# A change to a kernel

A Trainium2 kernel in raw Bass. Each change is traced through the code before it is run; then its result is given, and at the end why.

## The inputs

From the reference program:

~~~python
kernel_name = 'mk_conv_attn_hybrid_d2_conv_nhwc1024_r4_ac42e3'
~~~

The reference program's inputs, by name, type and shape:

~~~text
x: float32 [16, 16, 16, 256]
L0_conv_t: float32 [16]
L0_conv_weights1: float32 [16, 16, 16, 2]
L0_conv_ke_weights: float32 [4, 8, 32]
L0_conv_ke_bias: float32 [1, 1, 32]
L1_attn_W_q: float32 [256, 256]
L1_attn_W_k: float32 [256, 256]
L1_attn_W_v: float32 [256, 256]
L1_attn_W_o: float32 [256, 256]
L1_ffn_router_w: float32 [256, 8]
L1_ffn_w_fc: float32 [8, 256, 1024]
L1_ffn_w_proj: float32 [8, 1024, 256]
~~~

## The kernel

This version passes the check below. Parts that the changes do not touch are left out, as marked.

~~~python
from contextlib import ExitStack
import numpy as np
import concourse.bass as bass
from concourse import mybir
F32 = mybir.dt.float32
BF16 = mybir.dt.bfloat16
F32R = mybir.dt.float32r
I32 = mybir.dt.int32
ALU = mybir.AluOpType
ACT = mybir.ActivationFunctionType
AX_X = mybir.AxisListType.X
P = 128
B, HT, WI, D = 16, 16, 16, 256
TOK = B * HT * WI
SEQ = HT * WI
NT = TOK // P
DH = D // P
MODES = 16
MC = 2 * MODES
NG = WI * MC // P
HEADS, MIDCH = 4, 32
CHUNKS = 4
CB = B // CHUNKS
CT = CB * DH
GN_EPS, LN_EPS = 1e-5, 1e-5
E, DFF = 8, 1024
FC = DFF // P
PICKS = 2
PAIRS = B // 2
EARLY_PAIRS = PAIRS - 2
PT = NT // PAIRS
WHERE = 64
GS = 256
GROUPS = (TOK * PICKS - E) // GS + E
ROW_W, ROW_ID = D, D + E
ROW = D + E + 1
REGION = TOK + GS
LATE = 3
LATE_BEHIND = 3, 5, 7
assert LATE_BEHIND[-1] < TOK // GS
IDLE_ROW = E * REGION
MASKED = -2.0 ** 100
MAGIC = 1.5 * 2.0 ** 23
TWO_PI = 2.0 * np.pi
PI_LOW = 3.1415925
def two_pi_parts():
    parts, rest = [], TWO_PI
    for _ in range(3):
        step = 2.0 ** (np.floor(np.log2(rest)) - 8)
        parts.append(float(np.floor(rest / step) * step))
        rest -= parts[-1]
    return parts + [float(np.float32(rest))]
TIME_PARTS = (P, P, 3, HT)
CONV_PARTS = (NG * WI * 2, NG * WI * 2, 3 * MC, DH * MC, P, 2)
ATTN_PARTS = (P, P, 2 * P, 2 * PT * E, DH * E)
def split(a, parts):
    ends = np.cumsum(parts)
    return [a[:, int(end - n):int(end)] for end, n in zip(ends, parts)]
def constants():
# ... lines 60 to 64 left out
    idft = np.stack([np.cos(angle.T) * weight, -np.sin(angle.T) * weight], axis=1).reshape(MC, D)
# ... lines 66 to 70 left out
    masks = np.tile(masks, (4, 1, 1))
# ... lines 72 to 76 left out
    angles = np.stack([np.tile(freqs, 2), np.repeat([1.0, 0.0], half), np.repeat([0.0, 1.0], half)], axis=1)
# ... lines 78 to 81 left out
    experts = np.stack([np.tile(E - np.arange(E), (P, PT, 1)), np.tile(REGION * np.arange(E), (P, PT, 1))], axis=1)
# ... lines 83 to 89 left out
def hybrid_block(nc, x_tok_d, x_ch_d, time_in_d, conv_in_d, w_in_d, attn_in_d, w_ffn_d, c_ident_d, c_idft_d, c_fill_d,
                 c_ids_d, c_numbers_d, out_d, slots_d):
    with ExitStack() as ctx:
        start = -(-nc.sbuf_base // 32) * 32
        ctx.enter_context(nc.sbuf_tensor("arena", [P, nc.sbuf_usable_end - start - 64], mybir.dt.uint8))
        filled = {}
        def place(area, name, shape, dt=F32):
            at = filled.setdefault(area, AREAS[area][0])
            size = -(-int(np.prod(shape[1:])) * 4 // 32) * 32
            assert at + size <= AREAS[area][1], (area, name)
            filled[area] = at + size
            return nc.alloc_sbuf_tensor_at(name, shape, dt, offset=start + at)
        EXPERT = (DH * DFF + FC * D) * 4
        SENT_BYTES = 6912
        end = (nc.sbuf_usable_end - start - 64) // 32 * 32
        weights_at = end - E * EXPERT
        AREAS = {
# ... lines 107 to 113 left out
        def at(name, shape, dt=F32):
            return place("attention", name, shape, dt)
        def cv(name, shape, dt=F32):
            return place("conv", name, shape, dt)
        def ff(name, shape, dt=F32):
            return place("ffn", name, shape, dt)
        def ps(name):
            return ctx.enter_context(nc.psum_tensor(name, [P, 512], F32))
        def sem(name):
            return ctx.enter_context(nc.semaphore(name))
# ... lines 124 to 129 left out
        add_id = place("always", "add_id", [P, 2], I32)
        xc = cv("xc", [P, DH, TOK])
        time_in = cv("time_in", [MIDCH, sum(TIME_PARTS)])
        temb_rw, temb_iw, angles, t_row = split(time_in[:, :], TIME_PARTS)
        conv_in = cv("conv_in", [P, sum(CONV_PARTS)])
        mixr_w, mixi_w, masks, dft, group, bias = split(conv_in[:, :], CONV_PARTS)
        mixr_w, mixi_w = (a.rearrange("p (g o c) -> p g o c", g=NG, o=WI) for a in (mixr_w, mixi_w))
        masks = masks.rearrange("p (n m) -> p n m", n=3)
        dft = dft.rearrange("p (h m) -> p h m", h=DH)
        idft = cv("idft", [MC, D])
        w_in = cv("w_in", [P, 4, DH, D])
        wq, wk, wv, wo_t = (w_in[:, n] for n in range(4))
        mix_r = cv("mix_r", [P, NG, WI, MODES, 2])
        mix_i = cv("mix_i", [P, NG, WI, MODES, 2])
        mix_abs = cv("mix_abs", [P, WI, MODES, 2])
        sq = cv("sq", [P, NG * WI, 2])
        wsq = cv("wsq", [P, NG * WI])
        wabs = cv("wabs", [P, NG * WI])
        wabs_sum = cv("wabs_sum", [P, WI])
        ang = cv("ang", [MIDCH, 4, HT])
        emb = cv("emb", [MIDCH, HT])
        temb = cv("temb", [P, 2, HT])
        tsq = cv("tsq", [P, 2, HT])
        tpow = cv("tpow", [P, HT])
        tabs = cv("tabs", [P, HT])
        inv = cv("inv", [P, NG * HT])
        gst = cv("gst", [P, CHUNKS, CT, 6])
        gmv = cv("gmv", [P, CHUNKS, CT, 2])
        ggm = cv("ggm", [P, CHUNKS, CT, 2])
        gsq = cv("gsq", [P, CHUNKS, CT])
        gvar = cv("gvar", [P, CHUNKS, CT])
        gsd = cv("gsd", [P, CHUNKS, CT])
        grs = cv("grs", [P, CHUNKS, CT])
        gnb = cv("gnb", [P, CHUNKS, CT])
        zr = at("zr", [P, NG, B, HT])
        zi = at("zi", [P, NG, B, HT])
        x = at("x", [P, NT, D])
        power = at("power", [P, 4])
        attn_in = at("attn_in", [P, sum(ATTN_PARTS)])
        ident_in, causal, counting, experts, router = split(attn_in[:, :], ATTN_PARTS)
        counting = counting.rearrange("p (n q) -> p n q", n=2)
        experts = experts.rearrange("p (n t e) -> p n t e", n=2, t=PT)
        router = router.rearrange("p (h e) -> p h e", h=DH)
        causal_16 = at("causal_16", [P, P], BF16)
        ident_16 = at("ident_16", [P, P], BF16)
        spec_parts = at("spec_parts", [3 * MC, SEQ], F32R)
        idft_parts = at("idft_parts", [3 * MC, D], F32R)
        ids = place("sent", "ids", [P, NT], I32)
        fill = place("sent", "fill", [P, 2, ROW])
        spec = at("spec", [MC, TOK])
        qk_w = at("qk_w", [P, DH, D])
        vo_w = at("vo_w", [P, DH, D])
        st = at("st", [P, 4, 6])
        mv = at("mv", [P, 4, 2])
        rs = at("rs", [P, 4])
        xn = at("xn", [P, 2, D])
        xn2 = at("xn2", [P, 2, D])
        xn2_kept = at("xn2_kept", [P, NT, D])
        row = [place("sent", f"row{n}", [P, 2, ROW]) for n in range(2)]
        xn_t = at("xn_t", [P, DH, SEQ])
        xn2_t = at("xn2_t", [P, DH, SEQ])
        g_t = at("g_t", [P, DH, SEQ])
        v_b = at("v_b", [P, 2, D])
        p_b = at("p_b", [P, 3 * P])
# ... lines 194 to 209 left out
        before = at("before", [P, PT, E])
# ... lines 211 to 230 left out
        y = ff("y", [P, 2, D])
        psT1, psT2, psG, psV, psS, psP, psO, psI = banks = [ps(n) for n in (
            "psT1", "psT2", "psG", "psV", "psS", "psP", "psO", "psI")]
        ld_emb, ld_qkvo, ld_conv, ld_attn, ld_ident, ld_idft = (
            sem(n) for n in ("ld_emb", "ld_qkvo", "ld_conv", "ld_attn", "ld_ident", "ld_idft"))
        ld_x = [sem("ld_x_first"), sem("ld_x_rest")]
        ld_xc = [sem(f"ld_xc{c}") for c in range(CHUNKS)]
        emb_step, emb_ready, sin_ready, temb_mm, temb_step, temb_ready = (
            sem(n) for n in ("emb_step", "emb_ready", "sin_ready", "temb_mm", "temb_step", "temb_ready"))
        mix_built, wabs_step, wabs_ready, norm_mm, inv_step, inv_ready = (
            sem(n) for n in ("mix_built", "wabs_step", "wabs_ready", "norm_mm", "inv_step", "inv_ready"))
        qkvo_mm, qkvo_ready = sem("qkvo_mm"), sem("qkvo_ready")
        gn_step, gn_stats, gn_mm, gn_var, gn_sd, gn_rs, gn_done, gn_done_dve = (
            sem(n) for n in ("gn_step", "gn_stats", "gn_mm", "gn_var", "gn_sd", "gn_rs", "gn_done", "gn_done_dve"))
        dft_mm, z_ready, mix_mm, spec_ready = (sem(n) for n in ("dft_mm", "z_ready", "mix_mm", "spec_ready"))
        idft_step, idft_ready = sem("idft_step"), sem("idft_ready")
        spec_upper, spec_upper_act, idft_mm, x1_ready, xn_ready = (
            sem(n) for n in ("spec_upper", "spec_upper_act", "idft_mm", "x1_ready", "xn_ready"))
        stats_ready, mv_ready, var_ready, rs_ready = (
            [sem(f"{n}{norm}") for norm in (1, 2)] for n in ("stats_ready", "mv_ready", "var_ready", "rs_ready"))
        t1_mm, xnt_ready, g_mm, gt_ready, v_mm, v_ready, s_mm = (
            sem(n) for n in ("t1_mm", "xnt_ready", "g_mm", "gt_ready", "v_mm", "v_ready", "s_mm"))
        mask_ready, nmax_ready, probs_ready, pt_mm, pt_ready, pv_mm, rinv_ready = (
            sem(n) for n in ("mask_ready", "nmax_ready", "probs_ready", "pt_mm", "pt_ready", "pv_mm", "rinv_ready"))
        x2_ready, xn2_ready, t2_mm, xn2t_ready, r_mm, logits_ready = (
            sem(n) for n in ("x2_ready", "xn2_ready", "t2_mm", "xn2t_ready", "r_mm", "logits_ready"))
        power_ready = sem("power_ready")
        ld_route, ld_numbers, row_ready, pick_step, ones_ready = (
            sem(n) for n in ("ld_route", "ld_numbers", "row_ready", "pick_step", "ones_ready"))
        pool_passed, dve_passed, sp_passed, act_passed = (
            sem(n) for n in ("pool_passed", "dve_passed", "sp_passed", "act_passed"))
        kept, top_step, gap_ready, ratio_ready, weights_ready, picked_ready, before_ready = (
            sem(n) for n in ("kept", "top_step", "gap_ready", "ratio_ready", "weights_ready", "picked_ready", "before_ready"))
        where_mm, where_read, slot_step, slot_ready, row_filled, x2_stored = (
            sem(n) for n in ("where_mm", "where_read", "slot_step", "slot_ready", "row_filled", "x2_stored"))
        scattered = [sem("scattered_even"), sem("scattered_odd")]
        spec_lower = sem("spec_lower")
        wabs_summed, exp_loaded = sem("wabs_summed"), sem("exp_loaded")
        need_step, slots_complete, late_ready = sem("need_step"), sem("slots_complete"), sem("late_ready")
        rows_ready = sem("rows_ready")
        counts_mm, plan_step, plan_ready, filled_up, idle_stored = (
            sem(n) for n in ("counts_mm", "plan_step", "plan_ready", "filled_up", "idle_stored"))
        ld_w = sem("ld_w")
        xg_loaded, xg_t_mm, x_hi_ready, x_lo_ready, meta_read, up_mm, gelu_done, h_hi_ready, h_ready = (
            sem(n) for n in ("xg_loaded", "xg_t_mm", "x_hi_ready", "x_lo_ready", "meta_read", "up_mm", "gelu_done", "h_hi_ready", "h_ready"))
        fc_hi_ready, fc_lo_ready, pj_hi_ready, pj_lo_ready, down_mm, y_ready, id_ready, y_added = (
            sem(n) for n in ("fc_hi_ready", "fc_lo_ready", "pj_hi_ready", "pj_lo_ready", "down_mm", "y_ready", "id_ready", "y_added"))
        def gn_tile(c, n):
            at = (c * CB + n // DH) * SEQ
            return xc[:, n % DH, at:at + SEQ]
        def on(b):
            return not isinstance(b, int) or 0 <= b < B
        def later(b):
            return not isinstance(b, int) or b > 0
        def weights_in(eng, e):
            if e:
                eng.wait_ge(ld_w, 16 * e)
            eng.dma_start(w_ffn[:, (e + LATE) % E, :], w_ffn_d[e]).then_inc(ld_w, 16)
        def slots_there(eng):
            for half in range(2):
                eng.wait_ge(scattered[half], SENT * PAIRS)
            eng.wait_ge(filled_up, 16 * E)
        def load_group(eng, g):
            at_row = eng.value_load(table[0:1, 1, bass.ds(g, 1)], min_val=0, max_val=IDLE_ROW)
            eng.dma_start(xg[:, :, :], slots_d[bass.ds(at_row, GS)].rearrange("(s p) r -> p s r", p=P)).then_inc(xg_loaded, 16)
        def after_attention(eng):
            eng.wait_ge(x2_stored, 16 * (B + 1))
            eng.wait_ge(row_filled, B)
            eng.wait_ge(counts_mm, 1)
            eng.wait_ge(plan_ready, 2)
            eng.wait_ge(late_ready, 1)
        SENT = 16 * 2 * PICKS
        NORM_TILES = slice(0, 2), slice(2, 4)
        def slots_of(j):
            return slot_last if isinstance(j, int) and j == PAIRS - 1 else slot
        def g_on(g):
            return not isinstance(g, int) or 0 <= g < GROUPS
        def run_groups(eng, body):
            body(0, 0)
            pairs = (GROUPS - 2) // 2
            with eng.Fori(0, pairs) as i:
                body(i * 2 + 1, 1)
                body(i * 2 + 2, 0)
            for g in range(1 + 2 * pairs, GROUPS):
                body(g, g % 2)
        def on_pair(j):
            return not isinstance(j, int) or 0 <= j < PAIRS
        def run_attention(eng, body):
            for k in range(-1, 5):
                body(k, k % 2, (k - 4) // 2)
            with eng.Fori(0, (B - 8) // 2) as i:
                body(i * 2 + 5, 1, i)
                body(i * 2 + 6, 0, i + 1)
            for k in range(B - 3, B + 5):
                body(k, k % 2, (k - 4) // 2)
        block = ctx.enter_context(nc.Block())
        @block.sync
        def _(sp):
# ... lines 329 to 336 left out
            sp.dma_start(ident[:, :], c_ident_d).then_inc(ld_ident, 16)
            sp.dma_start(idft[:, :], c_idft_d).then_inc(ld_idft, 16)
            for n, at in enumerate((slice(0, NT // 4), slice(NT // 4, NT))):
                sp.dma_start(x[:, at, :], x_tok_d.rearrange("(n p) d -> p n d", p=P)[:, at, :]).then_inc(ld_x[n], 16)
# ... lines 341 to 352 left out
            with sp.Fori(0, B) as b:
                sp.wait_ge(x2_ready, b * 2 + 2)
                sp.dma_start(out_d[bass.ds(b * SEQ, SEQ)].rearrange("(s p) d -> p s d", p=P),
                             x[:, bass.ds(b * 2, 2), :]).then_inc(x2_stored, 16)
            sp.wait_ge(plan_ready, 2)
            for e in range(E):
# ... lines 359 to 378 left out
        def _(pool):
            nc.gpsimd.memset(power[:, :], -0.5).then_inc(power_ready, 1)
            pool.wait_ge(power_ready, 1)
            pool.sem_inc(slots_complete, 1)
            pool.wait_ge(ld_conv, 16)
            for src, dst, m in ((mixr_w, mix_r, 0), (mixi_w, mix_i, 1)):
                for g in range(NG):
                    nc.gpsimd.tensor_tensor(
                        dst[:, g], src[:, g].unsqueeze(2).broadcast_to([P, WI, MODES, 2]),
                        masks[:, m].rearrange("p (a x c) -> p a x c", a=1, c=2).broadcast_to([P, WI, MODES, 2]),
                        ALU.mult).then_inc(mix_built, 1)
            pool.wait_ge(wabs_summed, 1)
            nc.gpsimd.tensor_tensor(
                mix_abs[:, :], wabs_sum[:, :].rearrange("p (o x c) -> p o x c", x=1, c=1).broadcast_to([P, WI, MODES, 2]),
                masks[:, 2].rearrange("p (a x c) -> p a x c", a=1, c=2).broadcast_to([P, WI, MODES, 2]),
                ALU.mult).then_inc(mix_built, 1)
            def gate():
                pool.sem_inc(pool_passed, 1)
            def rsqrt(b, norm):
                t = NORM_TILES[norm]
                pool.wait_ge(var_ready[norm], b + 1)
                nc.gpsimd.tensor_tensor(rs[:, t], rs[:, t], power[:, t], ALU.pow).then_inc(rs_ready[norm], 1)
            def split_spec(b):
                this = spec[:, bass.ds(b * SEQ, SEQ)]
                pool.wait_ge(idft_mm, b)
                gate()
                nc.gpsimd.tensor_copy(spec_parts[0:MC, :], this).then_inc(spec_upper, 1)
                pool.wait_ge(spec_upper, b + 1)
                gate()
                nc.gpsimd.tensor_tensor(spec_parts[2 * MC:, :], this, spec_parts[0:MC, :].bitcast(F32),
                                        ALU.subtract).then_inc(spec_lower, 1)
                pool.wait_ge(spec_lower, b + 1)
                gate()
            def scatter(b, half, j):
                pool.wait_ge(row_filled, b + 1)
                pool.wait_ge(weights_ready, j + 1)
                gate()
                tiles = slice(2 * half, 2 * half + 2)
                to = slots_of(j)
                nc.gpsimd.tensor_copy(row[half][:, :, ROW_W:ROW_W + E], weights[:, tiles, :]).then_inc(row_ready, 1)
                nc.gpsimd.tensor_copy(row[half][:, :, ROW_ID].bitcast(I32), ids[:, bass.ds(b * 2, 2)]).then_inc(row_ready, 1)
                pool.wait_ge(row_ready, b * 2 + 2)
                pool.wait_ge(slot_ready, j + 1)
                gate()
                for s in range(2):
                    t = 2 * half + s
                    for n in range(PICKS):
                        nc.gpsimd.indirect_dma_start(
                            slots_d, bass.IndirectOffsetOnAxis(ap=to[:, n, t:t + 1], axis=0), row[half][:, s, :],
                            None).then_inc(scattered[half], 16)
            def pool_slot(k, odd, j):
                if on(k + 1):
                    rsqrt(k + 1, 0)
                if on(k + 2):
                    split_spec(k + 2)
                if on(k - 1):
                    rsqrt(k - 1, 1)
                if on(k - 5):
                    scatter(k - 5, 0 if odd else 1, j if odd else j - 1)
            pool.wait_ge(ld_route, 16 * 2)
            run_attention(pool, pool_slot)
            def add(g):
                if later(g):
                    pool.wait_ge(y_added, g * 32)
                pool.wait_ge(meta_read, g * 2 + 2)
                gate()
                nc.gpsimd.tensor_copy(add_id[:, :], slot_id[:, bass.ds(g, 1), :]).then_inc(id_ready, 1)
                pool.wait_ge(y_ready, g * 2 + 2)
                pool.wait_ge(id_ready, g + 1)
                gate()
                for s in range(2):
                    nc.gpsimd.indirect_dma_start(
                        out_d, bass.IndirectOffsetOnAxis(ap=add_id[:, s:s + 1], axis=0), y[:, s, :], None,
                        compute_op=ALU.add).then_inc(y_added, 16)
            def proj_lower(g):
                e = pool.value_load(table[0:1, 0, bass.ds(g, 1)], min_val=0, max_val=E - 1)
                for a in range(2):
                    pool.wait_ge(pj_hi_ready, g * 2 + a + 1)
                    nc.gpsimd.tensor_tensor(
                        pj_lo[:, 4 * a:4 * a + 4, :],
                        w_ffn[:, bass.ds(e, 1), (2 + a) * DFF:(3 + a) * DFF].rearrange("p a (c d) -> p (a c) d", d=D),
                        pj_hi[:, 4 * a:4 * a + 4, :].bitcast(F32), ALU.subtract).then_inc(pj_lo_ready, 1)
            after_attention(pool)
            slots_there(pool)
# ... lines 463 to 471 left out
        def _(act):
# ... lines 473 to 488 left out
            for n, (w, bank) in enumerate(((qk_w, psS), (vo_w, psP))):
                act.wait_ge(qkvo_mm, n + 1)
                nc.scalar.activation(w[:, :, :], bank[:, :], ACT.Copy).then_inc(qkvo_ready, 1)
            def copy(out, src, done, **kw):
                nc.scalar.activation(out, src, ACT.Copy, **kw).then_inc(done, 1)
            def normed_in(b):
                act.wait_ge(t1_mm, b + 1)
                if later(b):
                    act.wait_ge(s_mm, b)
                copy(xn_t[:, :, :], psT1[:, :], xnt_ready)
            def keys_in(b):
                act.wait_ge(g_mm, b + 1)
                copy(g_t[:, :, :], psG[:, :], gt_ready, scale=float(D) ** -0.5)
            def router_in(b):
                act.wait_ge(t2_mm, b + 1)
                if later(b):
                    act.wait_ge(r_mm, b)
                copy(xn2_t[:, :, :], psT2[:, :], xn2t_ready)
            def keep(b):
                act.wait_ge(xn2_ready, b * 2 + 2)
                copy(xn2_kept[:, bass.ds(b * 2, 2), :], xn2[:, :, :], kept)
            def probs_out(b):
                act.wait_ge(pt_mm, b + 1)
                if later(b):
                    act.wait_ge(pv_mm, b)
                copy(p_t[:, :], psP[:, 0:3 * P], pt_ready)
            def values(b):
                act.wait_ge(v_mm, b + 1)
                if later(b):
                    act.wait_ge(pv_mm, b)
                copy(v_b[:, :, :], psV[:, :], v_ready)
            def pick_ratio(j):
                act.wait_ge(gap_ready, j + 1)
                if later(j):
                    act.wait_ge(weights_ready, j)
                nc.scalar.activation(ratio[:, :], gap[:, :], ACT.Exp).then_inc(ratio_ready, 1)
            def fill_row(b, half, j):
                act.wait_ge(kept, b + 1)
                if later(j):
                    act.wait_ge(scattered[half], j * SENT)
                copy(row[half][:, :, 0:D], xn2_kept[:, bass.ds(b * 2, 2), :], row_filled)
            def softmax(b):
                act.wait_ge(nmax_ready, b + 1)
                if later(b):
                    act.wait_ge(pt_mm, b)
                    act.wait_ge(rinv_ready, b)
                nc.scalar.activation(p_b[:, 0:P], psS[:, 0:P], ACT.Exp, bias=nmax[:, 0:1],
                                     accum_out=rsum[:, 0:1]).then_inc(probs_ready, 1)
                nc.scalar.activation(p_b[:, P:3 * P], psS[:, P:3 * P], ACT.Exp, bias=nmax[:, 1:2],
                                     accum_out=rsum[:, 1:2]).then_inc(probs_ready, 1)
            def upper_spec(b):
                act.wait_ge(idft_mm, b)
                copy(spec_parts[MC:2 * MC, :], spec[:, bass.ds(b * SEQ, SEQ)], spec_upper_act)
            def act_slot(k, odd, j):
                if odd and on_pair(j):
                    pick_ratio(j)
                if on(k):
                    normed_in(k)
                if on(k - 1):
                    softmax(k - 1)
                if on(k - 1):
                    probs_out(k - 1)
                if on(k - 2):
                    router_in(k - 2)
                if on(k):
                    keys_in(k)
                if on(k - 2):
                    keep(k - 2)
                if on(k + 2):
                    upper_spec(k + 2)
                if on(k):
                    values(k)
                if on(k - 5):
                    fill_row(k - 5, 0 if odd else 1, j if odd else j - 1)
            run_attention(act, act_slot)
            def expert_of(g):
                return act.value_load(table[0:1, 0, bass.ds(g, 1)], min_val=0, max_val=E - 1)
            def fc_upper(g, par):
                e = expert_of(g)
                landed = act.value_load(table[0:1, 2, bass.ds(g, 1)], min_val=16, max_val=16 * E)
                if not isinstance(g, int) or g > 1:
                    act.wait_ge(up_mm, g * 4 - 4)
                act.wait_ge(ld_w, landed)
                for a in range(DH):
                    copy(fc_hi[par][:, a, :], w_ffn[:, bass.ds(e, 1), a * DFF:(a + 1) * DFF].rearrange("p a f -> p (a f)"),
                         fc_hi_ready)
            def proj_upper(g, a):
                e = expert_of(g)
                if later(g):
                    act.wait_ge(down_mm, g * 2 + a - 1)
                copy(pj_hi[:, 4 * a:4 * a + 4, :],
                     w_ffn[:, bass.ds(e, 1), (2 + a) * DFF:(3 + a) * DFF].rearrange("p a (c d) -> p (a c) d", d=D),
                     pj_hi_ready)
            def x_upper(g):
                act.wait_ge(xg_t_mm, g + 1)
                if later(g):
                    act.wait_ge(up_mm, g * 4)
                copy(x_hi[:, :, :], psS[:, :], x_hi_ready)
            def gelu(g, c):
                act.wait_ge(up_mm, g * 4 + c + 1)
                if c >= 2 or later(g):
                    act.wait_ge(h_ready, g * 4 + c - 1)
                nc.scalar.activation(h[:, c % 2, :, :], banks[c][:, :], ACT.Gelu).then_inc(gelu_done, 1)
            def outputs(g):
                act.wait_ge(down_mm, g * 2 + 2)
                if later(g):
                    act.wait_ge(y_added, g * 32)
                for s, bank in enumerate((psP, psO)):
                    nc.scalar.activation(y[:, s, :], bank[:, 0:D], ACT.Copy,
                                         scale=slot_w[:, bass.ds(g, 1), s]).then_inc(y_ready, 1)
            def act_group(g, par):
                if g_on(g + 1):
# ... lines 601 to 632 left out
        def _(dve):
            steps = [0]
            def link(ins):
                steps[0] += 1
                ins.then_inc(emb_step, 1)
                dve.wait_ge(emb_step, steps[0])
            v = nc.vector
            def alone(s, value):
                dve.wait_ge(s, value)
                dve.sem_inc(dve_passed, 1)
# ... lines 643 to 668 left out
            def gn_link(ins):
                gn_steps[0] += 1
                ins.then_inc(gn_step, 1)
                dve.wait_ge(gn_step, gn_steps[0])
            def gn_statistics(c):
                dve.wait_ge(ld_xc[c], 16)
                for n in range(CT):
                    ins = v.bn_stats(gst[:, c, n, :], gn_tile(c, n))
                gn_link(ins)
            def gn_moments(c):
                for n in range(CT):
                    ins = v.bn_aggr(gmv[:, c, n, :], gst[:, c, n, :])
                gn_link(ins)
                mean, var = gmv[:, c, :, 0], gmv[:, c, :, 1]
                gn_link(v.tensor_tensor(gsq[:, c, :], mean, mean, ALU.mult))
                v.tensor_tensor(var, var, gsq[:, c, :], ALU.add).then_inc(gn_stats, 1)
            def gn_variance(c):
                dve.wait_ge(gn_mm, c + 1)
                gn_link(v.tensor_copy(ggm[:, c, :, :], psO[:, 0:2 * CT]))
                gn_link(v.tensor_tensor(gsq[:, c, :], ggm[:, c, :, 0], ggm[:, c, :, 0], ALU.mult))
                gn_link(v.tensor_tensor(gvar[:, c, :], ggm[:, c, :, 1], gsq[:, c, :], ALU.subtract))
                v.tensor_scalar(gvar[:, c, :], gvar[:, c, :], GN_EPS, None, ALU.add).then_inc(gn_var, 1)
            def gn_scale(c):
                dve.wait_ge(gn_sd, c + 1)
                gn_link(v.reciprocal(grs[:, c, :], gsd[:, c, :]))
                v.scalar_tensor_tensor(gnb[:, c, :], ggm[:, c, :, 0], -1.0, grs[:, c, :], ALU.mult, ALU.mult).then_inc(gn_rs, 1)
# ... lines 695 to 705 left out
            dve.wait_ge(norm_mm, 1)
            v.tensor_scalar(inv[:, :], psI[:, 0:NG * HT], 1e-12, 1.0, ALU.add, ALU.max).then_inc(inv_step, 1)
            dve.wait_ge(inv_step, 1)
            v.reciprocal(inv[:, :], inv[:, :]).then_inc(inv_ready, 1)
            gn_scale(CHUNKS - 1)
            dve.wait_ge(gn_rs, CHUNKS)
            for n in range(CT // 2, CT):
                tile = gn_tile(CHUNKS - 1, n)
                v.tensor_scalar(tile, tile, ggm[:, CHUNKS - 1, n, 0:1], grs[:, CHUNKS - 1, n:n + 1], ALU.subtract,
                                ALU.mult).then_inc(gn_done_dve, 1)
            dve.wait_ge(ld_attn, 16)
            v.tensor_copy(causal_16[:, :], causal).then_inc(mask_ready, 1)
            v.tensor_copy(ident_16[:, :], ident_in).then_inc(mask_ready, 1)
            dve.wait_ge(ld_idft, 16)
            v.tensor_copy(idft_parts[0:MC, :], idft[:, :]).then_inc(idft_step, 1)
            v.tensor_copy(idft_parts[2 * MC:, :], idft[:, :]).then_inc(idft_ready, 1)
            dve.wait_ge(idft_step, 1)
            v.tensor_tensor(idft_parts[MC:2 * MC, :], idft[:, :], idft_parts[0:MC, :].bitcast(F32),
                            ALU.subtract).then_inc(idft_ready, 1)
            for g in range(NG):
                dve.wait_ge(dft_mm, g + 1)
                for z, c in ((zr, 0), (zi, 1)):
                    v.tensor_tensor(z[:, g, :, :], banks[g][:, 0:B * HT],
                                    temb[:, c:c + 1, :].broadcast_to([P, B, HT]), ALU.mult).then_inc(z_ready, 1)
            dve.wait_ge(inv_ready, 1)
            for o in range(WI):
                og, j = o // 4, o % 4
                if j == 0:
                    dve.wait_ge(mix_mm, og + 1)
                rows = slice(32 * j, 32 * j + 32)
                v.tensor_tensor(spec[:, :].rearrange("p (b t o) -> p b t o", b=B, o=WI)[:, :, :, o],
                                banks[4 + og][rows, 0:B * HT],
                                inv[rows, og * HT:(og + 1) * HT].unsqueeze(1).broadcast_to([32, B, HT]),
                                ALU.mult).then_inc(spec_ready, 1)
            def tiles_of(b):
                return x[:, bass.ds(b * 2, 2), :]
            def conv_out(b):
                dve.wait_ge(idft_mm, b + 1)
                v.tensor_tensor(tiles_of(b), psI[:, :], tiles_of(b), ALU.add).then_inc(x1_ready, 1)
            def sums_inverse(b):
                dve.wait_ge(probs_ready, b * 2 + 2)
                v.reciprocal(rinv[:, :], rsum[:, :]).then_inc(rinv_ready, 1)
            def attn_out(b):
                dve.wait_ge(pv_mm, b + 1)
                dve.wait_ge(rinv_ready, b + 1)
                rows = tiles_of(b)
                for s in range(2):
                    v.scalar_tensor_tensor(rows[:, s, :], psO[:, s * D:(s + 1) * D], rinv[:, s:s + 1], rows[:, s, :],
                                           ALU.mult, ALU.add).then_inc(x2_ready, 1)
            def variances(b, norm):
                t = NORM_TILES[norm]
                alone(stats_ready[norm], b + 1)
                for n in range(t.start, t.stop):
                    ins = v.bn_aggr(mv[:, n, :], st[:, n, :])
                ins.then_inc(mv_ready[norm], 1)
                dve.wait_ge(mv_ready[norm], b + 1)
                v.tensor_scalar(rs[:, t], mv[:, t, 1], LN_EPS, None, ALU.add).then_inc(var_ready[norm], 1)
            def normed(b, first, out, ready):
                rows = tiles_of(b)
                for s in range(2):
                    n = first + s
                    v.tensor_scalar(out[:, s, :], rows[:, s, :], mv[:, n, 0:1], rs[:, n:n + 1],
                                    ALU.subtract, ALU.mult).then_inc(ready, 1)
            def highest(b):
                dve.wait_ge(s_mm, b + 1)
                if later(b):
                    dve.wait_ge(probs_ready, b * 2)
                v.tensor_reduce(nmax[:, 0:1], psS[:, 0:P], AX_X, ALU.max, negate=True)
                v.tensor_reduce(nmax[:, 1:2], psS[:, P:3 * P], AX_X, ALU.max, negate=True).then_inc(nmax_ready, 1)
            def wide(a):
                return a.unsqueeze(2).broadcast_to([P, PT, E])
            def logits_in(b, half, where_too):
                dve.wait_ge(r_mm, b + 1)
                if where_too is not None:
                    dve.wait_ge(where_mm, where_too + 1)
                v.tensor_copy(logits[:, 2 * half:2 * half + 2, :], psT2[:, 0:2 * E]).then_inc(logits_ready, 1)
            def pick(j):
                STEPS = 11
                count = [0]
                def then(ins):
                    count[0] += 1
                    ins.then_inc(top_step, 1)
                    dve.wait_ge(top_step, j * STEPS + count[0])
                left = logits[:, :, :]
                dve.wait_ge(logits_ready, j * 2 + 2)
                for n in range(PICKS):
                    then(v.tensor_reduce(best[:, n, :], left, AX_X, ALU.max))
# ... lines 793 to 799 left out
                if later(j):
                    dve.wait_ge(ratio_ready, j)
                v.tensor_tensor(gap[:, :], best[:, 1, :], best[:, 0, :], ALU.subtract).then_inc(gap_ready, 1)
                assert count[0] == STEPS
            def count_picks(j):
# ... lines 805 to 814 left out
            def weigh(j):
                STEPS = 5
                count = [0]
                def then(ins):
                    count[0] += 1
                    ins.then_inc(pick_step, 1)
                    dve.wait_ge(pick_step, j * STEPS + count[0])
# ... lines 822 to 833 left out
            def find_slots(j):
                dve.wait_ge(where_mm, j + 1)
                v.tensor_tensor(where[:, :, :], psT2[:, WHERE:WHERE + PT * E], experts[:, 1], ALU.add).then_inc(where_read, 1)
                dve.wait_ge(where_read, j + 1)
                for n in range(PICKS):
# ... lines 839 to 847 left out
            def need_of_first():
                v.tensor_scalar(need[:, :], where[:, 0, 0:1], float(GS), -1.0,
                                ALU.is_ge, ALU.mult).then_inc(need_step, 1)
                dve.wait_ge(need_step, 1)
                v.tensor_scalar(need[:, :], need[:, :], 2.0, None, ALU.add).then_inc(need_step, 1)
                dve.wait_ge(need_step, 2)
                v.tensor_copy(first_need[:, :], need[:, :]).then_inc(need_step, 1)
            def dve_slot(k, odd, j):
# ... lines 856 to 868 left out
                if on_pair(j):
                    if odd:
                        weigh(j)
                    else:
                        pick(j)
                if on(k + 1):
                    dve.wait_ge(rs_ready[0], k + 2)
                    if later(k + 1):
                        dve.wait_ge(t1_mm, k + 1)
                    normed(k + 1, 0, xn, xn_ready)
                if on(k - 1):
                    attn_out(k - 1)
                    rows = tiles_of(k - 1)
                    for s in range(2):
                        alone(x2_ready, k * 2 + s - 1)
                        ins = v.bn_stats(st[:, 2 + s, :], rows[:, s, :])
                    ins.then_inc(stats_ready[1], 1)
                    variances(k - 1, 1)
                if on(k):
                    highest(k)
                if on(k - 2):
                    logits_in(k - 2, odd, j if odd and on_pair(j) else None)
                if on_pair(j):
                    if odd:
                        find_slots(j)
                        if isinstance(j, int) and j == EARLY_PAIRS:
                            need_of_first()
                    else:
                        count_picks(j)
                if on(k - 1):
                    dve.wait_ge(rs_ready[1], k)
                    if later(k - 1):
                        dve.wait_ge(t2_mm, k - 1)
                        dve.wait_ge(kept, k - 1)
                    normed(k - 1, 2, xn2, xn2_ready)
            dve.wait_ge(spec_ready, WI)
            v.tensor_copy(spec_parts[0:MC, :], spec[:, 0:SEQ]).then_inc(spec_upper, 1)
            v.tensor_copy(spec_parts[MC:2 * MC, :], spec[:, 0:SEQ]).then_inc(spec_upper_act, 1)
            dve.wait_ge(spec_upper, 1)
            v.tensor_tensor(spec_parts[2 * MC:, :], spec[:, 0:SEQ], spec_parts[0:MC, :].bitcast(F32),
                            ALU.subtract).then_inc(spec_lower, 1)
            dve.wait_ge(ld_x[0], 16)
            run_attention(dve, dve_slot)
            plan_steps = [0]
            def step(ins):
                plan_steps[0] += 1
                ins.then_inc(plan_step, 1)
                dve.wait_ge(plan_step, plan_steps[0])
            n_slots, n_groups, ends, ones = counts[:, 0], counts[:, 1], counts[:, 2], counts[:, 3]
            step(v.tensor_tensor(before[:, 0], before[:, PT - 1], picked[:, PT - 1], ALU.add))
# ... lines 919 to 951 left out
            def expert_of(g):
                return dve.value_load(table[0:1, 0, bass.ds(g, 1)], min_val=0, max_val=E - 1)
            def lower(out, whole, upper, done):
                v.tensor_tensor(out, whole, upper.bitcast(F32), ALU.subtract).then_inc(done, 1)
            def fc_lower(g, par):
                e = expert_of(g)
                for a in range(DH):
                    dve.wait_ge(fc_hi_ready, g * 2 + a + 1)
                    lower(fc_lo[par][:, a, :], w_ffn[:, bass.ds(e, 1), a * DFF:(a + 1) * DFF].rearrange("p a f -> p (a f)"),
                          fc_hi[par][:, a, :], fc_lo_ready)
            def x_lower(g):
                dve.wait_ge(x_hi_ready, g + 1)
                lower(x_lo[:, :, :], psS[:, :].rearrange("p (h n) -> p h n", h=DH), x_hi[:, :, :], x_lo_ready)
            def hidden(g, c):
                dve.wait_ge(gelu_done, g * 4 + c + 1)
                v.tensor_copy(h_hi[:, 2 * c:2 * c + 2, :], h[:, c % 2]).then_inc(h_hi_ready, 1)
                dve.wait_ge(h_hi_ready, g * 4 + c + 1)
                lower(h_lo[:, 2 * c:2 * c + 2, :], h[:, c % 2], h_hi[:, 2 * c:2 * c + 2, :], h_ready)
            def slot_meta(g):
                at = dve.value_load(table[0:1, 3, bass.ds(g, 1)], min_val=0, max_val=E - 1) + ROW_W
                alone(xg_loaded, g * 16 + 16)
                v.tensor_copy(slot_w[:, bass.ds(g, 1), :].rearrange("p a s -> p s a"), xg[:, :, bass.ds(at, 1)]).then_inc(meta_read, 1)
                v.tensor_copy(slot_id[:, bass.ds(g, 1), :].rearrange("p a s -> p s a"),
                              xg[:, :, ROW_ID:ROW_ID + 1].bitcast(I32)).then_inc(meta_read, 1)
# ... lines 976 to 993 left out
        def _(pe):
# ... lines 995 to 997 left out
            mm(psT1[:, 0:HT], temb_rw[:, :], emb[:, :], start=True, stop=True)
            mm(psT1[:, HT:2 * HT], temb_iw[:, :], emb[:, :], start=True, stop=True).then_inc(temb_mm, 1)
            pe.wait_ge(ld_conv, 16)
            def group_means(c):
                pe.wait_ge(gn_stats, c + 1)
                if c:
                    pe.wait_ge(gn_var, c)
                mm(psO[:, 0:2 * CT], group[:, :], gmv[:, c, :, :], start=True, stop=True).then_inc(gn_mm, 1)
            def fold(w, m, bank):
                for a in range(DH):
                    for e in range(DH):
                        ins = mm(bank[:, a * D:(a + 1) * D], w[:, e, a * P:(a + 1) * P], m[:, e, :],
                                 start=(e == 0), stop=(e == DH - 1))
                ins.then_inc(qkvo_mm, 1)
# ... lines 1012 to 1039 left out
            for og in range(NG):
                for g in range(NG):
                    for n, (w, z) in enumerate(((mix_r, zr), (mix_i, zi))):
                        if og == 0:
                            pe.wait_ge(z_ready, 2 * g + n + 1)
                        ins = mm(banks[4 + og][:, 0:B * HT],
                                 w[:, g, og * 4:(og + 1) * 4].rearrange("p o x c -> p (o x c)"),
                                 z[:, g].rearrange("p b t -> p (b t)"), start=(g == 0 and n == 0),
                                 stop=(g == NG - 1 and n == 1))
                ins.then_inc(mix_mm, 1)
            pe.wait_ge(ld_attn, 16)
            pe.wait_ge(ld_ident, 16)
            pe.wait_ge(idft_ready, 2)
            def idft_of(b):
                pe.wait_ge(spec_upper_act, b + 1)
                pe.wait_ge(spec_lower, b + 1)
                if later(b):
                    pe.wait_ge(x1_ready, b)
                for s in range(2):
                    ins = mm(psI[:, s * D:(s + 1) * D], spec_parts[:, s * P:(s + 1) * P], idft_parts[:, :], start=True, stop=True)
                ins.then_inc(idft_mm, 1)
            def transposes(b, rows, bank, ready, done, bank_read, pairs_read=None):
                pe.wait_ge(ready, b * 2 + 2)
                if later(b):
                    pe.wait_ge(bank_read, b)
                if pairs_read is not None:
                    pe.wait_ge(where_read, pairs_read)
                for hh in range(DH):
                    for s in range(2):
                        ins = nc.tensor.transpose(bank[:, hh * SEQ + s * P:hh * SEQ + (s + 1) * P],
                                                  rows[:, s, hh * P:(hh + 1) * P], ident[:, :])
                ins.then_inc(done, 1)
            def query_keys(b):
                pe.wait_ge(xnt_ready, b + 1)
                if later(b):
                    pe.wait_ge(gt_ready, b)
                for a in range(DH):
                    for hh in range(DH):
                        ins = mm(psG[:, a * SEQ:(a + 1) * SEQ], qk_w[:, hh, a * P:(a + 1) * P], xn_t[:, hh, :],
                                 start=(hh == 0), stop=(hh == DH - 1))
                ins.then_inc(g_mm, 1)
            def values(b):
                pe.wait_ge(xnt_ready, b + 1)
                if later(b):
                    pe.wait_ge(v_ready, b)
                for s in range(2):
                    for hh in range(DH):
                        ins = mm(psV[:, s * D:(s + 1) * D], xn_t[:, hh, s * P:(s + 1) * P], vo_w[:, hh, :],
                                 start=(hh == 0), stop=(hh == DH - 1))
                ins.then_inc(v_mm, 1)
            def route(b):
                pe.wait_ge(xn2t_ready, b + 1)
                for s in range(2):
                    for hh in range(DH):
                        ins = mm(psT2[:, s * E:(s + 1) * E], xn2_t[:, hh, s * P:(s + 1) * P],
                                 router[:, hh, :], start=(hh == 0), stop=(hh == DH - 1))
                ins.then_inc(r_mm, 1)
            def count_before(j):
                pe.wait_ge(before_ready, (j + 1) * (PT + 1))
                mm(psT2[:, WHERE:WHERE + PT * E], counting[:, 0, :], picked[:, :, :], start=True, stop=False)
                mm(psT2[:, WHERE:WHERE + PT * E], counting[:, 1, :], before[:, :, :], start=False, stop=True).then_inc(where_mm, 1)
            def scores(b):
                pe.wait_ge(gt_ready, b + 1)
# ... lines 1103 to 1112 left out
            def probs_t(b):
                pe.wait_ge(probs_ready, b * 2 + 2)
                if later(b):
                    pe.wait_ge(pt_ready, b)
                for n in range(3):
                    ins = nc.tensor.transpose(psP[:, n * P:(n + 1) * P], p_b[:, n * P:(n + 1) * P], ident[:, :])
                ins.then_inc(pt_mm, 1)
            def attend(b):
                pe.wait_ge(pt_ready, b + 1)
                pe.wait_ge(v_ready, b + 1)
                if later(b):
                    pe.wait_ge(x2_ready, b * 2)
                mm(psO[:, 0:D], p_t[:, 0:P], v_b[:, 0, :], start=True, stop=True)
                mm(psO[:, D:2 * D], p_t[:, P:2 * P], v_b[:, 0, :], start=True, stop=False)
                mm(psO[:, D:2 * D], p_t[:, 2 * P:3 * P], v_b[:, 1, :], start=False, stop=True).then_inc(pv_mm, 1)
            def pe_slot(k, odd, j):
                if isinstance(k, int) and k == 0:
                    fold(wv, wo_t, psP)
                    pe.wait_ge(qkvo_ready, 2)
                if on(k + 1):
                    idft_of(k + 1)
                if on(k):
                    transposes(k, xn, psT1, xn_ready, t1_mm, xnt_ready)
                if on(k):
                    query_keys(k)
                if on(k - 1):
                    probs_t(k - 1)
                if on(k - 2):
                    transposes(k - 2, xn2, psT2, xn2_ready, t2_mm, logits_ready, None if odd or not on_pair(j - 1) else j)
                if on(k - 2):
                    route(k - 2)
                if odd and on_pair(j):
                    count_before(j)
                if on(k - 1):
                    attend(k - 1)
                if on(k):
                    values(k)
                    scores(k)
# ... lines 1151 to 1156 left out
            pe.wait_ge(where_read, PAIRS)
            mm(psS[:, 0:E], counting[:, 1, :], before[:, 0], start=True, stop=True).then_inc(counts_mm, 1)
            def three(w_hi, w_lo, m_hi, m_lo):
                return (w_hi, m_hi), (w_hi, m_lo), (w_lo, m_hi)
# ... lines 1161 to 1198 left out
            def pe_group(g, par):
                up(g, par)
                if g_on(g + 1):
                    x_transposes(g + 1)
                down(g)
# ... lines 1204 to 1212 left out
    def rows(a):
        return np.ascontiguousarray(a.transpose(0, 2, 3, 1, 4).reshape(NG, P, WI, 2).transpose(1, 0, 2, 3))
# ... lines 1215 to 1237 left out
def kernel(**inputs):
# ... lines 1239 to 1242 left out
    for name, a in laid_out(inputs).items():
        a = np.ascontiguousarray(a)
        arrays["in_" + name] = a
        args.append(nc.dram_tensor("in_" + name, a.shape, mybir.dt.from_np(a.dtype), kind="ExternalInput").ap())
    args.append(nc.dram_tensor("out", (TOK + GS, D), F32, kind="ExternalOutput").ap())
    args.append(nc.dram_tensor("slots", (IDLE_ROW + GS, ROW), F32, kind="Internal").ap())
# ... lines 1249 to 1252 left out
~~~

## The check

Each version is built for the chip and then run in the instruction-level simulator with its race detector on. The run must end, and the outputs must be finite and agree with the reference within bounds. A version can fail by a data race, a semaphore race, a deadlock, NaN or inf, wrong values, a read of memory that it has not written, or a refusal by the build. The simulator fills memory that was never written with NaN and refuses most reads of bytes that still belong to an earlier tile.

## Change 1, to the kernel above

~~~diff
--- before.py
+++ after.py
@@ -546,16 +546,14 @@
                     normed_in(k)
                 if on(k - 1):
                     softmax(k - 1)
+                if on(k - 2):
+                    router_in(k - 2)
                 if on(k - 1):
                     probs_out(k - 1)
-                if on(k - 2):
-                    router_in(k - 2)
                 if on(k):
                     keys_in(k)
                 if on(k - 2):
                     keep(k - 2)
-                if on(k + 2):
-                    upper_spec(k + 2)
                 if on(k):
                     values(k)
                 if on(k - 5):
@@ -884,8 +882,6 @@
                         ins = v.bn_stats(st[:, 2 + s, :], rows[:, s, :])
                     ins.then_inc(stats_ready[1], 1)
                     variances(k - 1, 1)
-                if on(k):
-                    highest(k)
                 if on(k - 2):
                     logits_in(k - 2, odd, j if odd and on_pair(j) else None)
                 if on_pair(j):
@@ -901,6 +897,8 @@
                         dve.wait_ge(t2_mm, k - 1)
                         dve.wait_ge(kept, k - 1)
                     normed(k - 1, 2, xn2, xn2_ready)
+                if on(k):
+                    highest(k)
             dve.wait_ge(spec_ready, WI)
             v.tensor_copy(spec_parts[0:MC, :], spec[:, 0:SEQ]).then_inc(spec_upper, 1)
             v.tensor_copy(spec_parts[MC:2 * MC, :], spec[:, 0:SEQ]).then_inc(spec_upper_act, 1)
@@ -1133,12 +1131,12 @@
                     idft_of(k + 1)
                 if on(k):
                     transposes(k, xn, psT1, xn_ready, t1_mm, xnt_ready)
+                if on(k - 2):
+                    transposes(k - 2, xn2, psT2, xn2_ready, t2_mm, logits_ready, None if odd or not on_pair(j - 1) else j)
                 if on(k):
                     query_keys(k)
                 if on(k - 1):
                     probs_t(k - 1)
-                if on(k - 2):
-                    transposes(k - 2, xn2, psT2, xn2_ready, t2_mm, logits_ready, None if odd or not on_pair(j - 1) else j)
                 if on(k - 2):
                     route(k - 2)
                 if odd and on_pair(j):
~~~

### Trace

1. The hunks, in order.
 - ACT `act_slot`: `router_in(k - 2)` (reads psT2, writes xn2_t, waits `t2_mm`/`r_mm`) moves ahead of `probs_out(k - 1)` (reads psP, writes p_t).
 - Same hunk: the call `upper_spec(k + 2)` is deleted (wait `idft_mm`, write `spec_parts[MC:2 * MC]`, increment `spec_upper_act`).
 - DVE `dve_slot`: `highest(k)` (reads psS, writes nmax, increments `nmax_ready`) moves from after the second-norm variances to the end of the slot.
 - PE `pe_slot`: `transposes(k - 2, xn2, psT2, ...)` moves ahead of `query_keys(k)` and `probs_t(k - 1)`.

2. ACT move. Does `router_in` first starve PE? In slot k it needs `t2_mm >= k-1`. PE's producer, the xn2 transposes, now runs after `transposes(k, xn, ...)` and before `query_keys(k)`. It needs `xn2_ready >= 2(k-2)+2`, given by `normed(k-1, 2, ...)` at the end of DVE slot k-1. The `later` wait is `r_mm >= k-2`, posted by `route(k-3)` in PE slot k-1. `probs_out(k-1)` still waits for `pt_mm`, and `probs_t(k-1)` needs only `softmax(k-1)`, still earlier on ACT. Destinations and banks are distinct, and this move closes with no cycle.

3. Deleted `upper_spec`. Printed writers of `spec_parts[MC:2 * MC]` and posters of `spec_upper_act`:
 - DVE, once, before attention: `v.tensor_copy(spec_parts[MC:2 * MC, :], spec[:, 0:SEQ]).then_inc(spec_upper_act, 1)`.
 - ACT's `upper_spec(b)`, formerly called with b = k+2 for b = 1..15.

 Together that was 1 + 15 = 16 = B posts. The reader is `idft_of(b)`: `pe.wait_ge(spec_upper_act, b + 1)`, called for b = 0..15.

 Could another engine have taken over this third of the rows? Pool's `split_spec(b)` writes `spec_parts[0:MC, :]` with `spec_upper` and `spec_parts[2 * MC:, :]` with `spec_lower`; neither is the middle block nor its semaphore. No hunk adds a post. The top of `dve_slot` is left out, as are lines at the start of the ACT program, but the diff does not alter them. The old count was already exactly B, so a hidden extra post would have broken the meaning of `b + 1`.

4. By hand from here.
 - Trip k = -1. PE: `idft_of(0)` waits for `spec_upper_act >= 1`; DVE's copy gives 1, so it passes and `idft_mm` becomes 1. Pool: `rsqrt(0, 0)` and `split_spec(1)` (needs `idft_mm >= 1`), raising `spec_upper` and `spec_lower` to 2. ACT: its only work in this slot was `upper_spec(1)`, so now it does nothing.
 - Trip k = 0. PE: `fold(wv, wo_t, psP)`, then `qkvo_ready >= 2`, which ACT posts before attention, then `idft_of(1)` waiting for `spec_upper_act >= 2`. The value is 1 and stays 1. PE stops.
 - ACT in slot 0: `normed_in(0)` waits for `t1_mm >= 1`, posted by `transposes(0, xn, ...)`, which follows `idft_of(1)` on PE. ACT stops.
 - DVE: `conv_out(1)` needs `idft_mm >= 2`. Its call is in left-out lines, but wherever it stands, its post depends on PE.
 - Pool: `rsqrt(1, 0)` needs `var_ready[0] >= 2`, the variance of batch 1, which needs x after its convolution result. SP's loop waits on `x2_ready >= 2`, which needs `attend(0)`.

 Trips such as k = 7 (`idft_of(8)` needing 9) and k = 14 (needing 16) are never reached.

5. Does a race appear before the stop? Pool's `split_spec(1)` overwrites the upper and lower thirds only after `idft_mm >= 1`, attached to the last matmul of `idft_of(0)`. The middle third is no longer overwritten. DVE's initial copies are followed by the same waits as before. The moved blocks have done nothing by k = 0 on PE, so no unordered pair arises from them.

6. Moved `highest(k)`. It waits for `s_mm >= k+1`, posted by `scores(k)` at the end of PE slot k. `attend(k-1)` before it needs `x2_ready >= 2(k-1)`, from DVE slot k-1. Nothing DVE now runs earlier in slot k waits on `nmax_ready` of k; `softmax(k)` is in ACT slot k+1. Its new predecessor `normed(k-1, 2, ...)` waits for `kept >= k-1`, from `keep(k-3)` in ACT slot k-1. No cycle appears here.

7. Moved PE transposes. psT2 is guarded by `logits_ready >= k-2` and, in even slots, `where_read >= j`; both come from DVE slot k-1 or earlier. `find_slots` is partly left out, but its printed first lines post `where_read`. This closes too.

8. Weighing. The three moves hold on the printed lines. The deletion removes the sole supplier of `spec_upper_act` beyond 1, so PE waits in `idft_of(1)` on every schedule, and ACT, Pool, DVE and SP run dry behind it. A hang is forecast, before any output can be compared.

Verdict before the run: it deadlocks (chance of passing: 2 in 100).

### Result

The version deadlocked.

~~~text
DeadlockException: Deadlock detected!
simulate(): machine quiescent with 10 timeline(s) still parked — deadlock:
  The program has branches, so an instruction said to be still to come may never run.
  Core 0: PE is stuck at I-3677 (EventSemaphore, just before kernel.py:1057): spec_upper_act (Sem141) is 1 and must be >= 2. Everything found on this core that adds to it has run; DVE I-2165 (TensorCopy, kernel.py:904) is the last in program order.
  Core 0: PL is stuck at I-410 (TensorTensor, kernel.py:400): var_ready1 (Sem149) is 1 and must be >= 2. DVE I-2195 (TensorScalarPtr, kernel.py:760) would add 1, but comes 7 instructions after I-2185, where DVE is stuck; 8 more instructions would add to it.
  Core 0: DVE is stuck at I-2185 (TensorTensor, kernel.py:742): idft_mm (Sem142) is 1 and must be >= 2. PE I-3679 (Matmult, kernel.py:1057) would add 1, but comes 2 instructions after I-3677, where PE is stuck; 8 more instructions would add to it.
  Core 0: SP is stuck at I-4908 (FusedRegOps, just before kernel.py:355): x2_ready (Sem167) is 0 and must be >= 2. DVE I-2223 (TensorScalarPtr, kernel.py:751) would add 1, but comes 26 instructions after I-2185, where DVE is stu
~~~

## Trying a fix

Steps 3, 4 and 8 found it: PE's `spec_upper_act` at 1, needing 2, is `idft_of(1)`; DVE's `idft_mm`, Pool's `var_ready1` and SP's `x2_ready` follow. The message is cut in SP's line. The repair can restore the fifteen ACT copies and posts, at their former place.

~~~diff
--- before.py
+++ after.py
@@ -555,4 +555,6 @@
                 if on(k - 2):
                     keep(k - 2)
+                if on(k + 2):
+                    upper_spec(k + 2)
                 if on(k):
                     values(k)
~~~

One DVE post plus fifteen ACT posts give 16. Each copy waits for `idft_mm` of the previous batch, so its overwrite follows PE's read. The three moves now run for the first time. Step 6 misplaces one producer: `kept >= k - 1` comes from `keep(k - 2)` in ACT slot k, which still needs nothing from `highest(k)`. The remaining risk lies in left-out waits, such as those of `scores`, and looks small. Chance of passing: 91 in 100.

The patched version passed the check.

The pass confirms that the three moves hold together once the posts are back; no run tested a move alone. The patch cures the fault: the fifteen restored posts make up the count. It gives up the deletion of `upper_spec(k + 2)` and adds no other order. That the left-out waits are harmless was a guess, which this check bears out; the patched version was not run on a chip.

## Why change 1 failed

The rule comes from the code: a wait for a count needs increments that add up to that count, and `idft_of(b)` waits with `pe.wait_ge(spec_upper_act, b + 1)`. Before the change, the ACT call `upper_spec(k + 2)` supplied every post after DVE's first.

A chip would be harmed too: nothing printed can raise the semaphore past 1, and the Trainium skill's page on debugging hangs lists unsatisfiable semaphore waits as a cause (not run).

The trace in hindsight. The forecast was right. Step 3 decided it by counting posts of `spec_upper_act`; step 4 named the waits of PE, DVE, Pool and SP that the message reports.

Step 2 is false in "given by `normed(k-1, 2, ...)` at the end of DVE slot k-1": the call in that slot is for batch k-2, and `highest` now follows it. Step 6 is false in "from `keep(k-3)` in ACT slot k-1": `keep(b)` brings `kept` to b+1, so `kept >= k-1` comes from `keep(k-2)` in ACT slot k. Step 2 is also false in "`probs_t(k-1)` needs only `softmax(k-1)`": for later batches it also waits for `pt_ready >= k-1`, which `probs_out(k-2)` posts in ACT slot k-1. None of these touches the finding.

Step 4 left open where `conv_out` is called; the message confirms that DVE waits there. The patched version keeps all three moves and passes, so together they neither deadlock nor race in this check.

To carry over. When a change deletes a call that posts a semaphore, list every remaining post and compare the total with the largest count still waited for, here 1 against `b + 1` up to 16.
